# Three selective-scan layers, then a state-space mixer and routed expert feed-forward

A Trainium2 kernel in raw Bass, and a series of changes to it. Each change is traced through the code, then its result is given.

Each layer walks over groups of 372 columns, and `layer_bodies` gives every engine the same list of group bodies. SP loads `xT`, stores `dx` and `parts`, and broadcasts rows into the ring `u`; the tensor engine spreads delta into the `db` slots and forms the projections, the scalar engine takes exponentials and copies `prep`, the vector engine scans, and Pool multiplies `u` by `Bt`. Work for the next group is threaded through the current body, so `xT`, `stk`, `Bt` and `Cst` are double buffered. After the last layer the columns are reloaded into `h3` and `mix_steps` runs the state-space mixer and the expert feed-forward chunk by chunk. All order between engines and DMAs comes from explicit semaphores; most thresholds are computed from the running group number `G(at)` or, in the mixer, from the chunk number.

## The inputs

The reference program's inputs, by name, type and shape:

~~~text
x: float32 [128, 375, 64]
L0_tok_A_log: float32 [3, 64, 64]
L0_tok_D: float32 [3, 64]
L0_tok_W_dbc: float32 [3, 129, 64]
L0_tok_W_dt: float32 [3, 64, 1]
L0_tok_b_dt: float32 [3, 64]
L0_attn_Lambda_re: float32 [64]
L0_attn_Lambda_im: float32 [64]
L0_attn_B: float32 [64, 64, 2]
L0_attn_C: float32 [64, 64, 2]
L0_attn_D: float32 [64]
L0_attn_log_step: float32 [64, 1]
L0_ffn_router_w: float32 [32, 64]
L0_ffn_router_b: float32 [32]
L0_ffn_W1: float32 [32, 64, 16]
L0_ffn_b1: float32 [32, 16]
L0_ffn_W2: float32 [32, 16, 64]
L0_ffn_b2: float32 [32, 64]
~~~

## The kernel

This version passes the check below. Parts that the changes do not touch are left out, as marked.

~~~python
import concourse.bass as bass
from concourse import mybir
from contextlib import ExitStack
FP32 = mybir.dt.float32
BF16 = mybir.dt.bfloat16
ALU = mybir.AluOpType
ACT = mybir.ActivationFunctionType
D = 64
NS = 64
P = 128
LAYERS = 3
LENGTHS = (372, 186, 93)
W0 = 372
PAIR = 2 * W0
BANK = 512
PAIRS = D // 2
TILES_G = 4
TPAIRS = PAIRS // TILES_G
EPT = D // TILES_G
SLOTS = 3
CHUNK = 2
CHUNKS = PAIRS // CHUNK
HALVES = 2
PRODS = CHUNKS // HALVES
RING = 4
PARTS = 3
QR = P // TILES_G
TB = 16
CG = 4
KB = 6
FILLS = KB // 2
COLS_Z = KB * CG * TB
T3 = LENGTHS[2]
SEQS = W0 // T3
TOK = 124
NTOK = W0 // TOK
E_FFN, H_FFN = 32, 16
EXP_PER_TILE = P // H_FFN
TILES = E_FFN // EXP_PER_TILE
COLD = -1e30
TWO_PI = 6.283185307179586
# ... lines 42 to 44 left out
ROUND = 12582912.0
PI_LO = 3.1415925
EXPS_ON_JOINT_TABLE = 6
def known_below(n, limit):
    return isinstance(n, int) and n < limit
def tower(nc, io, hs, out_dram, n_batch):
# ... lines 51 to 55 left out
    def G(at):
        l, g = at
        return gbase[l] + g
    ctx = ExitStack()
    with ctx:
        def sb(name, shape, dt=FP32):
            return ctx.enter_context(nc.sbuf_tensor(name, shape, dt))
        def ps(name, n):
            return ctx.enter_context(nc.psum_tensor(name, [P, n], FP32))
        def sem(name):
            return ctx.enter_context(nc.semaphore(name))
# ... lines 67 to 96 left out
        prep = ps("prep_bank", BANK)
        dx_d = [nc.dram_tensor(f"dx_rows{i}", (P, W0), FP32, kind="Internal").ap() for i in range(2)]
        parts_d = nc.dram_tensor("delta_parts", (PARTS, P, W0), BF16, kind="Internal").ap()
        y_d = nc.dram_tensor("y_rows", (KB, TB, 2 * CG, D), FP32, kind="Internal").ap()
        s_first, s_const, s_cast, s_dout, s_zero = sem("first_constants_loaded"), sem("constants_loaded"), sem("spread_cast"), sem("d_out_ready"), sem("zeros_set")
        s_aexp, s_aneg = sem("a_exp"), sem("a_neg_ready")
        s_x0, s_x, s_xP = sem("first_x_loaded"), sem("x_loaded"), sem("x_reloaded")
        s_item, s_read = sem("item_written"), sem("item_read")
        s_abs, s_w, s_one, s_ln = sem("abs_done"), sem("w_done"), sem("one_done"), sem("ln_done")
        s_delta, s_dx, s_neg = sem("delta_summed"), sem("dx_done"), sem("neg_eye_ready")
        s_hi, s_rest, s_mid, s_rest2, s_lo = (sem("delta_hi"), sem("rest_summed"), sem("delta_mid"),
                                              sem("rest_of_rest_summed"), sem("delta_lo"))
        s_dxd, s_pd, s_stk = sem("dx_stored"), sem("parts_stored"), sem("stack_loaded")
        s_bc = [sem(f"broadcast{i}_loaded") for i in range(RING)]
        s_arg, s_dec, s_scan, s_u = sem("decay_args"), sem("decay_done"), sem("scan_done"), sem("u_done")
        s_z, s_zev = sem("z_written"), sem("z_read")
        s_diag, s_yT, s_Y, s_post, s_store = (sem("y_rows_stored"), sem("yT_loaded"), sem("Y_written"),
                                              sem("y_out_done"), sem("h_stored"))
        chunks = groups[-1]
        h3 = z_flat[0]
# ... lines 117 to 139 left out
        bank_o = prep[:, 0:W0]
        last_fills = [zb, bank_xb, bank_vb]
        DEC = tables[:, 0:W0]
        T1R, T1I, COS, NSIN = [tables[:, W0 + i * T3:W0 + (i + 1) * T3] for i in range(4)]
        times, ang, red, kk, half_sin, tt0, tt1 = [z_flat[1][:, i * T3:(i + 1) * T3] for i in range(7)]
        s5c, col = z_flat[1][:, 700:703], z_flat[1][:, 704:728]
        m_h3 = [sem(f"m_h{i}_loaded") for i in range(3)]
        m_load, m_small, m_expand = sem("m_weights_loaded"), sem("m_small_loaded"), sem("m_expand_cast")
        m_tab, m_acol, m_abig, m_chain, m_tables = (sem("m_tables_step"), sem("m_cols_exp"), sem("m_sins"),
                                                    sem("m_dve_chain"), sem("m_tables_done"))
        m_set = sem("m_consts_set")
        A = {n: sem("A_" + n) for n in ("xc", "sq", "var", "log", "rstd", "u", "bu", "du", "prod", "w", "z", "qpool", "qdve", "turned", "y", "h")}
        B = {n: sem("B_" + n) for n in ("xc", "sq", "var", "log", "rstd", "u", "logits", "pick", "coldT", "copied",
                                        "hid", "relu", "down", "fin", "out")}
        N_WEIGHTS, N_SMALL = 15, 2
        def chunk(c):
            return h3[:, bass.ds(c * W0, W0)]
        def stage(i, lag):
            if isinstance(i, int) and not 0 <= i - lag < chunks:
                return None
            return i - lag
        def mix_steps(eng, steps, body):
            for i in steps:
                if isinstance(i, int):
                    body(i % 2, i)
                else:
                    with eng.Fori(2, chunks // 2 - 1) as k:
                        for half in range(2):
                            body(half, 2 * k + half)
        FIRST_STEPS, OTHER_STEPS = (0, 1), (2, 3, None, *range(chunks - 2, chunks + 4))
        block = ctx.enter_context(nc.Block())
        N_FIRST, N_CONST = 3, 8
        def x_is_loaded(n):
            return (s_x, 16 * n) if n else (s_x0, 16)
        def pair_slot(turn, p):
            return db[(turn + p) % SLOTS][:, BANK - W0:BANK + W0]
        def source(at):
            l, g = at
            return (io["x"] if l == 0 else hs[l - 1])[:, bass.ds(g * W0, W0)]
        def layer_bodies(eng, body):
            def group(l, g):
                n = groups[l]
                here = (l, g)
                if isinstance(g, int) and g < 2:
                    prev = (l, g - 1) if g else ((l - 1, groups[l - 1] - 1) if l else None)
                    before = (l - 1, groups[l - 1] - 2 + g) if l else None
                else:
                    prev, before = (l, g - 1), (l, g - 2)
                if isinstance(g, int) and g == n - 1:
                    after = (l + 1, 0) if l + 1 < LAYERS else None
                else:
                    after = (l, g + 1)
                return here, prev, before, after
            def turn(l, g):
                return PAIRS * (gbase[l] + g) % SLOTS
            for l in range(LAYERS):
                n = groups[l]
                for g in range(n):
                    body(g % 2, turn(l, g), *group(l, g))
        LAST = (LAYERS - 1, groups[-1] - 1)
        BEFORE_LAST = (LAYERS - 1, groups[-1] - 2)
        @block.sync
        def _(sp):
            def load_x(at, buf):
                l, g = at
                n = G(at)
                if not known_below(n, 2):
                    sp.wait_ge(s_read, 3 * (n - 1))
                if l:
                    sp.wait_ge(s_store, 16 * (gbase[l - 1] + 2 * g + 2))
                sp.dma_start(xT[buf][:, :], source(at)).then_inc(s_x if n else s_x0, 16)
            def store_dx(at, buf):
                sp.wait_ge(s_dx, G(at) + 1)
                sp.dma_start(dx_d[buf], dx[:, :]).then_inc(s_dxd, 16)
            def store_parts(at):
                sp.wait_ge(s_lo, G(at) + 1)
                sp.dma_start(parts_d.rearrange("c p t -> p c t"), parts[:, :, :]).then_inc(s_pd, 16)
            def load_stack(at, buf):
                n = G(at)
                sp.wait_ge(s_pd, 16 * (n + 1))
                src = parts_d.rearrange("c (r q) t -> (c r) q t", q=TILES_G)
                sp.dma_start(stk[buf][0:PARTS * QR, :, :], src).then_inc(s_stk, 16)
            def broadcast(at, buf, c):
                n = G(at)
                prod, half = divmod(c, HALVES)
                if c == 0:
                    sp.wait_ge(s_dxd, 16 * (n + 1))
                if not known_below(n, 1) or prod >= RING:
                    sp.wait_ge(s_scan, PAIRS * n + CHUNK * (c + 1 - HALVES * RING))
                rows = dx_d[buf].rearrange("(b c e) t -> b c (e t)", b=2, e=2 * CHUNK)
                for b in range(2):
                    src = rows[b, c:c + 1, :].broadcast_to([NS, CHUNK * PAIR])
                    dst = u[prod % RING][b:P:2, half * CHUNK * PAIR:(half + 1) * CHUNK * PAIR]
                    sp.dma_start(dst, src).then_inc(s_bc[prod % RING], 16)
            def diagonal(at, buf, t):
                n = G(at)
                if t == 0:
                    sp.wait_ge(s_zev, FILLS * TILES_G * (n + 1))
                src = z_sb[buf][t:P:TB, :, t, :]
                dst = y_d.rearrange("k t j e -> t j k e")[t]
                sp.dma_start(dst, src).then_inc(s_diag, 16)
            def load_yT(at):
                n = G(at)
                sp.wait_ge(s_diag, 16 * TB * (n + 1))
                sp.dma_start(yT[:, :, :], y_d.rearrange("k t (g b) e -> (t g) k (b e)", b=2)).then_inc(s_yT, 16)
            def reload_x(at):
                n = G(at)
                if not known_below(n, 1):
                    sp.wait_ge(s_post, n)
                sp.dma_start(xP[:, :], source(at)).then_inc(s_xP, 16)
            def store_h(at):
                l, g = at
                n = W0 // 2 if pair_mean[l] else W0
                sp.wait_ge(s_post, G(at) + 1)
                sp.dma_start(hs[l][:, bass.ds(g * n, n)], y_out[:, 0:n]).then_inc(s_store, 16)
            def body(half, turn, here, prev, before, after):
                for c in range(CHUNKS):
                    broadcast(here, half, c)
                    if c == 0:
                        store_parts(here)
                    if c == 2:
                        load_stack(here, half)
                    if c == 4 and after and after != (0, 1):
                        load_x(after, 1 - half)
                    if c == 7 and before:
                        store_h(before)
                    if c == 8 and prev:
                        reload_x(prev)
                    if 10 <= c < 15 and prev:
                        for t in range((0, 3, 7, 10, 13)[c - 10], (3, 7, 10, 13, 16)[c - 10]):
                            diagonal(prev, 1 - half, t)
                    if c == 13 and after:
                        store_dx(after, 1 - half)
                    if c == 15 and prev:
                        load_yT(prev)
            first = (0, 0)
            sp.dma_start(s5c, io["s5c"]).then_inc(m_small, 16)
            sp.dma_start(times, io["times"]).then_inc(m_small, 16)
            load_x(first, 0)
            sp.dma_start(wdt[:, :, :], io["wdt"].rearrange("l p m -> p l m")).then_inc(s_first, 16)
            sp.dma_start(cols[:, :], io["cols"]).then_inc(s_first, 16)
            sp.dma_start(eye[:, :], io["ident"]).then_inc(s_first, 16)
            for dst, src in ((wB, io["wB"]), (wC, io["wC"]), (a_log, io["a_log"]), (d_diag, io["d_diag"])):
                sp.dma_start(dst[:, :, :], src.rearrange("l p m -> p l m")).then_inc(s_const, 16)
            sp.dma_start(own[:, :], io["own"]).then_inc(s_const, 16)
            sp.dma_start(tmap[:, :], io["tmap"]).then_inc(s_const, 16)
            for i in range(2):
                sp.dma_start(hT[i][:, 0:EPT * P // 2], io["spread"][:, i * EPT * P // 2:(i + 1) * EPT * P // 2]).then_inc(s_const, 16)
            load_x((0, 1), 1)
            store_dx(first, 0)
            layer_bodies(sp, body)
            scans = PAIRS * G(LAST)
            sp.wait_ge(s_scan, scans + 3 * PAIRS // 4)
            for dst, name in ((center_w, "center_w"), (mean_w, "mean_w"), (b_re, "b_re"), (b_im, "b_im"), (s5_diag, "s5_diag"),
                              (c_re, "c_re"), (c_im, "c_im"), (rw, "rw"), (rb, "rb"), (rev, "rev"), (expand_f, "expand"),
                              (b2, "b2"), (b1, "b1"), (w1, "w1"), (w2, "w2")):
                sp.dma_start(dst, io[name]).then_inc(m_load, 16)
            first, last = 2, chunks - 2
            sp.wait_ge(s_diag, 16 * TB * G(LAST))
            sp.wait_ge(s_store, 16 * G(BEFORE_LAST))
            for at, end in ((0, first), (first, last)):
                sp.dma_start(h3[:, at * W0:end * W0], hs[-1][:, at * W0:end * W0]).then_inc(m_h3[at > 0], 16)
            store_h(BEFORE_LAST)
            reload_x(LAST)
            for t in range(TB):
                diagonal(LAST, 1, t)
            load_yT(LAST)
            store_h(LAST)
            sp.wait_ge(s_store, 16 * gbase[LAYERS])
            sp.dma_start(h3[:, last * W0:chunks * W0], hs[-1][:, last * W0:]).then_inc(m_h3[2], 16)
            with sp.Fori(0, chunks) as c:
                sp.wait_ge(B["fin"], c + 1)
                sp.dma_start(out_dram[:, bass.ds(c * W0, W0)], fin).then_inc(B["out"], 16)
            sp.wait_ge(B["out"], 16 * chunks)
        @block.tensor
        def _(pe):
            pe.wait_ge(s_first, 16 * N_FIRST)
            pe.wait_ge(s_zero, 5)
            def spread_delta(at, buf, turn, p):
                l, _ = at
                n = G(at)
                T = LENGTHS[l]
                if p == 0:
                    pe.wait_ge(s_stk, 16 * (n + 1))
                if p >= SLOTS or not known_below(n, 1):
                    pe.wait_ge(s_scan, PAIRS * n + p - SLOTS + 1)
                q, i = divmod(p, TPAIRS)
                slot = pair_slot(turn, p).rearrange("p (e s t) -> p e s t", e=2, t=T)
                src = stk[buf][0:PARTS * QR, :, :].rearrange("p r (s t) -> p r s t", t=T)
                for e in range(2):
                    er = 2 * i + e
                    nc.tensor.matmul(slot[:, e, :, 1:], spread[0:PARTS * QR, TILES_G * q + er // TILES_G, :],
                                     src[:, er % TILES_G, :, 1:], start=True, stop=True).then_inc(s_arg, 1)
            def fill(at, buf, q, i, bank):
                n = G(at)
                f = FILLS * (TILES_G * n + q) + i
# ... lines 336 to 341 left out
                for kk in range(2):
                    for g in range(CG):
                        t0 = TB * (CG * (2 * i + kk) + g)
                        h = hT[q % 2][:, t0:t0 + EPT * W0].rearrange("p (e t) -> p e t", t=W0)[:, :, 0:TB]
                        last = nc.tensor.matmul(bank[TB * 2 * g:TB * 2 * (g + 1), kk * EPT * TB:(kk + 1) * EPT * TB],
                                                Cst[buf][:, CG * (2 * i + kk) + g, :, :], h,
                                                start=True, stop=True, tile_position=(0, 2 * TB * g))
                last.then_inc(s_z, 1)
            def keep_busy(at, buf, q):
                if q or not known_below(G(at), 1):
                    pe.wait_ge(s_zev, FILLS * (TILES_G * G(at) + q))
                for _ in range(3):
                    nc.tensor.matmul(zb[:, 0:W0], spread[0:PARTS * QR, 0, :], stk[buf][0:PARTS * QR, 0, :],
                                     start=True, stop=True)
            def keep_busy_in_prep(at, buf, before):
                pe.wait_ge(s_post, G(before) + 1)
                for _ in range(3):
                    nc.tensor.matmul(prep[:, 0:W0], spread[0:PARTS * QR, 0, :], stk[buf][0:PARTS * QR, 0, :],
                                     start=True, stop=True)
            def item(at, buf, i):
                l, _ = at
                n = G(at)
                if i == 0:
                    pe.wait_ge(*x_is_loaded(n))
                    if not known_below(n, 3):
                        pe.wait_ge(s_post, n - 2)
                    elif n:
                        pe.wait_ge(s_read, 3 * n)
                elif i == 1:
                    pe.wait_ge(s_lo, n + 1)
                else:
                    pe.wait_ge(s_read, 3 * n + 2)
# ... lines 374 to 390 left out
            def take_off(at, i):
                n = G(at)
                if i == 0:
                    pe.wait_ge(s_hi, n + 1)
                    pe.wait_ge(s_dx, n + 1)
                else:
                    pe.wait_ge(s_mid, n + 1)
                nc.tensor.matmul(prep[:, 0:W0], eye[:, :], delta[:, :], start=True, stop=False)
                for j in range(i + 1):
                    last = nc.tensor.matmul(prep[:, 0:W0], neg_eye[:, :], parts[:, j, :], start=False, stop=(j == i))
                last.then_inc((s_rest, s_rest2)[i], 1)
            def times_D(at, after):
                l, _ = at
                pe.wait_ge(s_xP, 16 * (G(at) + 1))
                if after:
                    pe.wait_ge(s_read, 3 * (G(after) + 1))
# ... lines 407 to 410 left out
                else:
                    nc.tensor.matmul(prep[:, 0:W0], d_diag[:, l, :], xP[:, :], start=True, stop=False)
            def to_channels(at, part):
                l, _ = at
                n = G(at)
# ... lines 416 to 423 left out
                if part == 2:
                    last.then_inc(s_Y, 1)
            def body(half, turn, here, prev, before, after):
                for p in range(PAIRS):
                    spread_delta(here, half, turn, p)
                    q, i = divmod(p, TPAIRS)
                    if i in (2, 4, 6):
                        if q:
                            fill(here, half, q - 1, i // 2 - 1, zb)
                        elif prev:
                            fill(prev, 1 - half, TILES_G - 1, i // 2 - 1, zb)
                    if p in (8, 16, 24, 25) or p == 1 and prev:
                        keep_busy(here, half, -1 if p == 1 else q - 1)
                    if after and p in (0, 17, 19):
                        item(after, 1 - half, (0, 17, 19).index(p))
                    if after and p in (5, 7, 9):
                        sum_delta(after, (5, 7, 9).index(p))
                    if after and p in (13, 15):
                        take_off(after, (13, 15).index(p))
                    if prev and p == 23:
                        times_D(prev, after)
                    if prev and p in (25, 27, 29):
                        to_channels(prev, (25, 27, 29).index(p))
                    if prev and p == 31:
                        keep_busy_in_prep(here, half, prev)
# ... lines 449 to 461 left out
            def last_fill(i):
                fill(LAST, 1, TILES_G - 1, i, last_fills[i])
            def mm(dst, wt, src, start=True, stop=True):
                return nc.tensor.matmul(dst, wt, src, start=start, stop=stop)
            def center(s, c, dst):
                if s is A:
                    if not known_below(c, 1):
                        pe.wait_ge(A["prod"], 4 * c)
                    if isinstance(c, int) and c in (0, 2, chunks - 2):
                        pe.wait_ge(m_h3[(0, 2, chunks - 2).index(c)], 16)
                else:
                    pe.wait_ge(A["h"], c + 1)
                    if not known_below(c, 1):
                        pe.wait_ge(B["pick"], 5 * c - 3)
                mm(dst, center_w, chunk(c)).then_inc(s["xc"], 1)
            def variance(s, c, dst, sq):
                pe.wait_ge(s["sq"], c + 1)
                if s is B and not known_below(c, 1):
                    pe.wait_ge(B["copied"], 2 * c)
                mm(dst, mean_w, sq).then_inc(s["var"], 1)
            def drive(c):
                pe.wait_ge(A["u"], c + 1)
                mm(bank_v, b_re, uA)
                mm(bank_x, b_im, uA).then_inc(A["bu"], 1)
            def open_y(c):
                if not known_below(c, 1):
                    pe.wait_ge(A["h"], c)
                mm(bank_y, s5_diag, uA, stop=False).then_inc(A["du"], 1)
            def output(c):
                pe.wait_ge(A["turned"], 2 * c + 2)
                mm(bank_y, c_re, re, start=False, stop=False)
                mm(bank_y, c_im, nim, start=False).then_inc(A["y"], 1)
            def route(half, c):
                pe.wait_ge(B["u"], c + 1)
                n = 2 * E_FFN
                mm(bank_xb[0:TOK, 0:n * NTOK], ones_row[0:1, 0:TOK], rb, stop=False)
                for j in range(NTOK):
                    last = mm(bank_xb[0:TOK, n * j:n * (j + 1)], uB[half][:, TOK * j:TOK * (j + 1)], rw,
                              start=False, stop=(j == NTOK - 1))
                last.then_inc(B["logits"], 1)
            def turn(c):
                pe.wait_ge(B["pick"], 5 * c + 5)
                for j in range(NTOK):
                    last = nc.tensor.transpose(bank_vb[:, TOK * j:TOK * (j + 1)],
                                               cold_rows[0:TOK, P * j:P * (j + 1)], eye[0:TOK, 0:TOK])
                last.then_inc(B["coldT"], 1)
            def up(half, c, k):
                if k or not known_below(c, 1):
# ... lines 510 to 521 left out
            def open_o(c):
                pe.wait_ge(B["copied"], 2 * c + 2)
                if not known_below(c, 1):
                    pe.wait_ge(B["fin"], c)
                mm(bank_o, b2, hot, stop=False)
            def down(c, k):
                pe.wait_ge(B["relu"], 2 * (TILES * c + k + 1))
                for b in range(2):
                    last = nc.tensor.matmul(bank_o[D * b:D * (b + 1), :], w2[:, D * k:D * (k + 1)], hid[k % 2][b],
                                            start=False, stop=(k == TILES - 1), tile_position=(0, D * b))
                last.then_inc(B["down"], 1)
# ... lines 533 to 584 left out
        def _(act):
# ... lines 586 to 595 left out
            def decay(at, turn, p):
                l, g = at
                T = LENGTHS[l]
# ... lines 599 to 610 left out
                last.then_inc(s_dec, 1)
            def read_z(at, buf, q, i, bank):
                n = G(at)
                act.wait_ge(s_z, FILLS * (TILES_G * n + q) + i + 1)
                if q == 0 and i == 0 and not known_below(n, 2):
                    act.wait_ge(s_diag, 16 * TB * (n - 1))
                src = bank.rearrange("p (k e t) -> p k t e", k=2, e=EPT)
                nc.scalar.copy(z_sb[buf][:, 2 * i:2 * i + 2, :, q * EPT:(q + 1) * EPT], src).then_inc(s_zev, 1)
            def absolute(at):
                l, _ = at
                act.wait_ge(s_item, 3 * G(at) + 1)
                sc, bi = cols[:, 2 * l:2 * l + 1], cols[:, 2 * l + 1:2 * l + 2]
                nc.scalar.activation(t_abs[:, :], prep[:, 0:W0], ACT.Abs, scale=sc, bias=bi).then_inc(s_abs, 1)
            def positive(at):
                l, _ = at
                if not known_below(G(at), 1):
                    act.wait_ge(s_delta, G(at))
                sc, bi = cols[:, 2 * l:2 * l + 1], cols[:, 2 * l + 1:2 * l + 2]
                nc.scalar.activation(t_relu[:, :], prep[:, 0:W0], ACT.Relu, scale=sc, bias=bi).then_inc(s_read, 1)
            def take_B(at, buf):
                n = G(at)
                act.wait_ge(s_item, 3 * n + 2)
                if not known_below(n, 2):
                    act.wait_ge(s_u, PRODS * (n - 1))
                nc.scalar.copy(Bt[buf][:, :], prep[:, 0:W0]).then_inc(s_read, 1)
            def take_C(at, buf, b):
                n = G(at)
                if b == 0:
                    act.wait_ge(s_item, 3 * n + 3)
                    if not known_below(n, 2):
                        act.wait_ge(s_z, FILLS * TILES_G * (n - 1))
                ins = nc.scalar.activation(Cst[buf][:, :, b, :], prep[:, 0:COLS_Z].rearrange("p (k t) -> p k t", t=TB),
                                           ACT.Identity, scale=own[:, b:b + 1])
                if b == 1:
                    ins.then_inc(s_read, 1)
            def decayed(at):
                act.wait_ge(s_abs, G(at) + 1)
                if not known_below(G(at), 1):
                    act.wait_ge(s_delta, G(at))
                nc.scalar.activation(t_w[:, :], t_abs[:, :], ACT.Exp, scale=-1.0).then_inc(s_w, 1)
            def one_plus(at):
                act.wait_ge(s_w, G(at) + 1)
                nc.scalar.activation(t_one[:, :], t_w[:, :], ACT.Identity, scale=-1.0, bias=minus[:, 0:1]).then_inc(s_one, 1)
            def logarithm(at):
                act.wait_ge(s_w, G(at) + 1)
                nc.scalar.activation(t_ln[:, :], t_w[:, :], ACT.Ln, bias=1.0).then_inc(s_ln, 1)
            def high(at):
                n = G(at)
                act.wait_ge(s_delta, n + 1)
                if not known_below(n, 1):
                    act.wait_ge(s_pd, 16 * n)
                nc.scalar.copy(delta[:, :], prep[:, 0:W0])
                nc.scalar.copy(parts[:, 0, :], prep[:, 0:W0]).then_inc(s_hi, 1)
            def middle(at):
                act.wait_ge(s_rest, G(at) + 1)
                nc.scalar.copy(parts[:, 1, :], prep[:, 0:W0]).then_inc(s_mid, 1)
            def low(at):
                act.wait_ge(s_rest2, G(at) + 1)
                nc.scalar.copy(parts[:, 2, :], prep[:, 0:W0]).then_inc(s_lo, 1)
            def post(at):
                l, _ = at
                n = G(at)
                act.wait_ge(s_Y, n + 1)
                if not known_below(n, 1):
                    act.wait_ge(s_store, 16 * n)
                w = W0 // 2 if pair_mean[l] else W0
                nc.scalar.copy(y_out[:, 0:w], prep[:, 0:w]).then_inc(s_post, 1)
            def body(half, turn, here, prev, before, after):
                for p in range(PAIRS):
                    decay(here, turn, p)
                    q, i = divmod(p, TPAIRS)
                    if i in (2, 4, 6):
                        if q:
                            read_z(here, half, q - 1, i // 2 - 1, zb[:, :])
                        elif prev:
                            read_z(prev, 1 - half, TILES_G - 1, i // 2 - 1, zb[:, :])
                    if prev and p == 29:
                        post(prev)
                    if not after:
                        continue
                    if p == 0:
                        absolute(after)
                    if p == 1:
                        positive(after)
                    if p == 3:
                        decayed(after)
                    if p == 5:
                        one_plus(after)
                    if p == 7:
                        logarithm(after)
                    if p == 9:
                        high(after)
                    if p == 13:
                        middle(after)
                    if p == 15:
                        low(after)
                    if p == 17:
                        take_B(after, 1 - half)
                    if p in (19, 21):
                        take_C(after, 1 - half, (19, 21).index(p))
# ... lines 711 to 716 left out
            act.wait_ge(m_tab, 2)
            nc.scalar.activation(NSIN, red, ACT.Sin, scale=-1.0).then_inc(m_abig, 1)
            nc.scalar.activation(half_sin, red, ACT.Sin, scale=0.5).then_inc(m_abig, 1)
            nc.scalar.add_instruction(mybir.InstLoadActFuncSet(
                name=nc.get_next_instruction_name(), engine=mybir.EngineType.Activation, ins=[], outs=[],
                act_func_set_id=EXPS_ON_JOINT_TABLE))
            high(first)
            middle(first)
            low(first)
            act.wait_ge(s_const, 16 * N_CONST)
            take_B(first, 0)
            nc.scalar.activation(a_log[:, :, :], a_log[:, :, :], ACT.Exp).then_inc(s_aexp, 1)
            act.wait_ge(s_aexp, 1)
            nc.scalar.mul(a_neg[:, :, :], a_log[:, :, :], -1.0).then_inc(s_aneg, 1)
            for l in range(LAYERS):
                last = nc.scalar.mul(d_diag[:, l, :], d_diag[:, l, :], 0.5 if pair_mean[l] else 1.0)
            last.then_inc(s_dout, 1)
            take_C(first, 0, 0)
            take_C(first, 0, 1)
            act.wait_ge(s_aneg, 1)
            layer_bodies(act, body)
            def square(s, c, xc, sq):
                act.wait_ge(s["xc"], c + 1)
                nc.scalar.activation(sq, xc, ACT.Square).then_inc(s["sq"], 1)
            def inverse_std(s, c, src, log, dst):
                act.wait_ge(s["var"], c + 1)
                nc.scalar.activation(log, src, ACT.Ln, bias=eps).then_inc(s["log"], 1)
                act.wait_ge(s["log"], c + 1)
                nc.scalar.activation(dst, log, ACT.Exp, scale=-0.5).then_inc(s["rstd"], 1)
            def copy_cold(c):
                act.wait_ge(B["coldT"], c + 1)
                nc.scalar.copy(coldT, bank_vb[:, 0:W0]).then_inc(B["copied"], 1)
                nc.scalar.activation(hot, bank_vb[:, 0:W0], ACT.Identity, scale=-1.0, bias=1.0).then_inc(B["copied"], 1)
            def rectify(c, k):
                act.wait_ge(B["hid"], TILES * c + k + 1)
                if k >= 2 or not known_below(c, 1):
                    act.wait_ge(B["down"], TILES * c + k - 1)
                for b in range(2):
                    nc.scalar.activation(hid[k % 2][b], bank_h[b], ACT.Relu, bias=b1[:, k:k + 1]).then_inc(B["relu"], 1)
            def step(half, i):
# ... lines 757 to 772 left out
                if e is not None:
                    for k in range(1, TILES):
                        rectify(e, k)
            act.wait_ge(m_load, 16 * N_WEIGHTS)
            act.wait_ge(m_set, 3)
            mix_steps(act, FIRST_STEPS, step)
            nc.scalar.copy(expand, expand_f.rearrange("p (k m) -> p k m", m=P)).then_inc(m_expand, 1)
            post(LAST)
            act.wait_ge(s_pd, 16 * gbase[LAYERS])
            mix_steps(act, OTHER_STEPS, step)
        @block.vector
        def _(dve):
            tt = nc.vector.tensor_tensor
            nc.vector.memset(zero[:, :], 0.0).then_inc(s_zero, 1)
            nc.vector.memset(minus[:, :], -1.0).then_inc(s_zero, 1)
# ... lines 788 to 791 left out
            def scan(at, turn, p):
                n = G(at)
                q, i = divmod(p, TPAIRS)
                if i == 0 and (not known_below(n, 1) or q >= 2):
                    dve.wait_ge(s_z, FILLS * (TILES_G * n + q - 1))
                c, part = divmod(p, HALVES * CHUNK)
                if part == 0:
                    dve.wait_ge(s_u, PRODS * n + c + 1)
                dve.wait_ge(s_dec, PAIRS * n + p + 1)
                nc.vector.tensor_tensor_scan(hT[q % 2][:, i * PAIR:(i + 1) * PAIR], pair_slot(turn, p),
                                             u[c % RING][:, part * PAIR:(part + 1) * PAIR], 0.0,
                                             ALU.mult, ALU.add).then_inc(s_scan, 1)
            def times_x(at, buf):
                n = G(at)
                dve.wait_ge(s_hi, n + 1)
                dve.wait_ge(*x_is_loaded(n))
                if not known_below(n, 1):
                    dve.wait_ge(s_dxd, 16 * n)
                tt(dx[:, :], prep[:, 0:W0], xT[buf][:, :], ALU.mult).then_inc(s_dx, 1)
            def body(half, turn, here, prev, before, after):
                for p in range(PAIRS):
                    scan(here, turn, p)
                    if after and p == 9:
                        times_x(after, 1 - half)
            dve.wait_ge(m_small, 16 * N_SMALL)
            seen = [0]
            def then(ins):
                seen[0] += 1
                ins.then_inc(m_chain, 1)
                dve.wait_ge(m_chain, seen[0])
            ts, stt = nc.vector.tensor_scalar, nc.vector.scalar_tensor_tensor
            def cc(i):
                return col[:, i:i + 1]
            lre, lim = s5c[:, 0:1], s5c[:, 1:2]
            dve.wait_ge(m_acol, 1)
            tt(cc(1), lre, cc(0), ALU.mult).then_inc(m_tab, 1)
            then(tt(cc(2), lim, cc(0), ALU.mult))
            def reduce_angle(a, k, out):
                then(ts(k, a, 1.0 / TWO_PI, ROUND, ALU.mult, ALU.add))
                then(ts(k, k, ROUND, None, ALU.subtract))
                then(stt(out, k, -C1, a, ALU.mult, ALU.add))
                then(stt(out, k, -C2, out, ALU.mult, ALU.add))
                then(stt(out, k, -C3, out, ALU.mult, ALU.add))
# ... lines 835 to 842 left out
            for i in range(2):
                src = hT[i][:, 0:EPT * P // 2].rearrange("p (r m) -> p r m", m=P)
                last = nc.vector.tensor_copy(spread[:, i * EPT // 2:(i + 1) * EPT // 2, :], src)
            last.then_inc(s_cast, 1)
            dve.wait_ge(s_cast, 1)
            times_x((0, 0), 0)
# ... lines 849 to 876 left out
            def seqs(t):
                return t.rearrange("p (s t) -> p s t", s=SEQS)
            def every(t):
                return t.unsqueeze(1).broadcast_to([P, SEQS, T3])
# ... lines 881 to 888 left out
            def add_output(c):
                dve.wait_ge(A["y"], c + 1)
                tt(chunk(c), chunk(c), bank_y, ALU.add).then_inc(A["h"], 1)
            def products(c):
                dve.wait_ge(A["bu"], c + 1)
                if not known_below(c, 1):
                    dve.wait_ge(A["w"], 2 * c)
                for i, (bank, table) in enumerate(((bank_v, T1R), (bank_x, T1I), (bank_v, T1I), (bank_x, T1R))):
                    tt(seqs(pr[i]), seqs(bank), every(table), ALU.mult).then_inc(A["prod"], 1)
            def pick(c):
# ... lines 899 to 902 left out
                def e3(t):
                    return t[0:TOK, 0:2 * NTOK * E_FFN].rearrange("p (j e) -> p j e", e=E_FFN)
                def over(t):
                    return t[0:TOK, :].unsqueeze(2).broadcast_to(shape)
# ... lines 907 to 915 left out
                cold = cold_rows[0:TOK, :].rearrange("p (j e) -> p j e", e=D)[:, :, 0:E_FFN]
                tt(cold, e3(score), over(top2), ALU.not_equal).then_inc(B["pick"], 1)
            def scans(c):
                if not known_below(c, 1):
# ... lines 920 to 924 left out
            def turn_back(c):
                dve.wait_ge(A["z"], 2 * c + 2)
                if not known_below(c, 1):
                    dve.wait_ge(A["turned"], 2 * c)
                tt(seqs(q[2]), seqs(zi), every(NSIN), ALU.mult).then_inc(A["qdve"], 1)
                tt(seqs(q[3]), seqs(zi), every(COS), ALU.mult).then_inc(A["qdve"], 1)
            def finish(c):
                dve.wait_ge(B["down"], TILES * c + TILES)
                if not known_below(c, 1):
                    dve.wait_ge(B["out"], 16 * c)
                stt(fin, bank_o, 0.0, chunk(c), ALU.max, ALU.add).then_inc(B["fin"], 1)
            def step(half, i):
# ... lines 937 to 950 left out
                if b is not None:
                    pick(b)
            dve.wait_ge(m_load, 16 * N_WEIGHTS)
            mix_steps(dve, FIRST_STEPS, step)
            mix_steps(dve, OTHER_STEPS, step)
        @block.gpsimd
        def _(pool):
            tt = nc.gpsimd.tensor_tensor
            def inject(at, buf, c):
                n = G(at)
                slot = c % RING
                pool.wait_ge(s_bc[slot], 32 * HALVES * (PRODS // RING * n + c // RING + 1))
                if c == 0:
                    pool.wait_ge(s_read, 3 * n + 2)
                here = u[slot][:, :].rearrange("p (e t) -> p e t", t=W0)
                tt(here, here, Bt[buf][:, :].unsqueeze(1).broadcast_to([P, 2 * HALVES * CHUNK, W0]), ALU.mult).then_inc(s_u, 1)
            def body(half, turn, here, prev, before, after):
                for c in range(PRODS):
                    inject(here, half, c)
            layer_bodies(pool, body)
            def seqs(t):
                return t.rearrange("p (s t) -> p s t", s=SEQS)
            def every(t):
                return t.unsqueeze(1).broadcast_to([P, SEQS, T3])
            def turn(c):
                pool.wait_ge(A["z"], 2 * c + 1)
                tt(seqs(q[0]), seqs(zr), every(COS), ALU.mult).then_inc(A["qpool"], 1)
                tt(seqs(q[1]), seqs(zr), every(NSIN), ALU.mult).then_inc(A["qpool"], 1)
                if not known_below(c, 1):
                    pool.wait_ge(A["y"], c)
                pool.wait_ge(A["qdve"], 2 * c + 1)
                pool.wait_ge(A["qpool"], 2 * c + 1)
                tt(re, q[0], q[2], ALU.add).then_inc(A["turned"], 1)
                pool.wait_ge(A["qdve"], 2 * c + 2)
                pool.wait_ge(A["qpool"], 2 * c + 2)
                tt(nim, q[1], q[3], ALU.subtract).then_inc(A["turned"], 1)
            def turn_drive(c):
                if not known_below(c, 1):
                    pool.wait_ge(A["z"], 2 * c)
                pool.wait_ge(A["prod"], 4 * c + 2)
                tt(wr, pr[0], pr[1], ALU.subtract).then_inc(A["w"], 1)
                pool.wait_ge(A["prod"], 4 * c + 4)
                tt(wi, pr[2], pr[3], ALU.add).then_inc(A["w"], 1)
            def step(half, i):
                a, y = [stage(i, lag) for lag in range(2)]
                if y is not None:
                    turn(y)
                if a is not None:
                    turn_drive(a)
            pool.wait_ge(m_tables, 1)
            mix_steps(pool, FIRST_STEPS, step)
            mix_steps(pool, OTHER_STEPS, step)
def _lay_out(x):
# ... lines 1004 to 1011 left out
    def per_batch(w, by_b_in=False, by_b_out=False):
        z = np.zeros(w.shape[:-2] + ((2, w.shape[-2]) if by_b_in else (w.shape[-2], 2))
                     + ((2, w.shape[-1]) if by_b_out else (w.shape[-1], 2)), f)
        for b in range(2):
            at = (Ellipsis,) + ((b, slice(None)) if by_b_in else (slice(None), b)) + ((b, slice(None)) if by_b_out else (slice(None), b))
            z[at] = w
        return z.reshape(w.shape[:-2] + (2 * w.shape[-2], 2 * w.shape[-1]))
# ... lines 1019 to 1022 left out
    out["own"] = np.tile(np.eye(2, dtype=f), (NS, 1))
# ... lines 1024 to 1026 left out
    out["cols"] = np.tile(cols.reshape(2 * LAYERS, D).T, (2, 1))
    d_diag = np.zeros((LAYERS, P, P), f)
    d_diag[:, at, at] = np.tile(x["L0_tok_D"], (1, 2))
# ... lines 1030 to 1054 left out
    out["times"] = np.tile(np.arange(T3, dtype=f), (P, 1))
    out["rw"] = per_batch(x["L0_ffn_router_w"].T, by_b_out=True)[order]
    out["rb"] = np.tile(x["L0_ffn_router_b"], 2 * NTOK).reshape(1, -1)
    out["w1"] = np.tile(x["L0_ffn_W1"].transpose(1, 0, 2).reshape(D, TILES * P), (2, 1))
# ... lines 1059 to 1067 left out
    out["rev"] = np.tile(np.arange(E_FFN, 0, -1).astype(f), (P, 2 * NTOK))
    return {k: np.ascontiguousarray(v) for k, v in out.items()}
def build(nc, io, out_dram, n_batch):
    pairs = n_batch // 2
    hs = [nc.dram_tensor(f"h_after{l}", (P, pairs * LENGTHS[min(l + 1, LAYERS - 1)]), FP32, kind="Internal").ap()
          for l in range(LAYERS)]
    tower(nc, io, hs, out_dram, n_batch)
def kernel(**inputs):
# ... lines 1076 to 1081 left out
    io = {k[3:]: nc.dram_tensor(k, v.shape, FP32, kind="ExternalInput").ap() for k, v in arrays.items()}
    out = nc.dram_tensor("out_h", (P, n_batch // 2 * T3), FP32, kind="ExternalOutput").ap()
# ... lines 1084 to 1087 left out
~~~

## The check

Each version is built for the chip and then run in the instruction-level simulator with its race detector on. The run must end, and the outputs must be finite and agree with the reference within bounds. A version can fail by a data race (a PSUM bank conflict among them), a semaphore race, a deadlock, NaN or inf, wrong values, a read of memory that it has not written, or a refusal by the build. The simulator fills memory that was never written with NaN and refuses most reads of bytes that still belong to an earlier tile.

## Change 1, to the kernel above

~~~diff
--- before.py
+++ after.py
@@ -17,6 +17,7 @@
 TILES_G = 4
 TPAIRS = PAIRS // TILES_G
 EPT = D // TILES_G
+ROUND_OF_GROUPS = 6
 SLOTS = 3
 CHUNK = 2
 CHUNKS = PAIRS // CHUNK
@@ -100,7 +101,7 @@
         y_d = nc.dram_tensor("y_rows", (KB, TB, 2 * CG, D), FP32, kind="Internal").ap()
         s_first, s_const, s_cast, s_dout, s_zero = sem("first_constants_loaded"), sem("constants_loaded"), sem("spread_cast"), sem("d_out_ready"), sem("zeros_set")
         s_aexp, s_aneg = sem("a_exp"), sem("a_neg_ready")
-        s_x0, s_x, s_xP = sem("first_x_loaded"), sem("x_loaded"), sem("x_reloaded")
+        s_x, s_xP = sem("x_loaded"), sem("x_reloaded")
         s_item, s_read = sem("item_written"), sem("item_read")
         s_abs, s_w, s_one, s_ln = sem("abs_done"), sem("w_done"), sem("one_done"), sem("ln_done")
         s_delta, s_dx, s_neg = sem("delta_summed"), sem("dx_done"), sem("neg_eye_ready")
@@ -143,8 +144,7 @@
         T1R, T1I, COS, NSIN = [tables[:, W0 + i * T3:W0 + (i + 1) * T3] for i in range(4)]
         times, ang, red, kk, half_sin, tt0, tt1 = [z_flat[1][:, i * T3:(i + 1) * T3] for i in range(7)]
         s5c, col = z_flat[1][:, 700:703], z_flat[1][:, 704:728]
-        m_h3 = [sem(f"m_h{i}_loaded") for i in range(3)]
-        m_load, m_small, m_expand = sem("m_weights_loaded"), sem("m_small_loaded"), sem("m_expand_cast")
+        m_load, m_h3, m_small, m_expand = sem("m_weights_loaded"), sem("m_h_loaded"), sem("m_small_loaded"), sem("m_expand_cast")
         m_tab, m_acol, m_abig, m_chain, m_tables = (sem("m_tables_step"), sem("m_cols_exp"), sem("m_sins"),
                                                     sem("m_dve_chain"), sem("m_tables_done"))
         m_set = sem("m_consts_set")
@@ -169,8 +169,6 @@
         FIRST_STEPS, OTHER_STEPS = (0, 1), (2, 3, None, *range(chunks - 2, chunks + 4))
         block = ctx.enter_context(nc.Block())
         N_FIRST, N_CONST = 3, 8
-        def x_is_loaded(n):
-            return (s_x, 16 * n) if n else (s_x0, 16)
         def pair_slot(turn, p):
             return db[(turn + p) % SLOTS][:, BANK - W0:BANK + W0]
         def source(at):
@@ -207,7 +205,7 @@
                     sp.wait_ge(s_read, 3 * (n - 1))
                 if l:
                     sp.wait_ge(s_store, 16 * (gbase[l - 1] + 2 * g + 2))
-                sp.dma_start(xT[buf][:, :], source(at)).then_inc(s_x if n else s_x0, 16)
+                sp.dma_start(xT[buf][:, :], source(at)).then_inc(s_x, 16)
             def store_dx(at, buf):
                 sp.wait_ge(s_dx, G(at) + 1)
                 sp.dma_start(dx_d[buf], dx[:, :]).then_inc(s_dxd, 16)
@@ -259,7 +257,7 @@
                         store_parts(here)
                     if c == 2:
                         load_stack(here, half)
-                    if c == 4 and after and after != (0, 1):
+                    if c == 4 and after:
                         load_x(after, 1 - half)
                     if c == 7 and before:
                         store_h(before)
@@ -285,7 +283,6 @@
             sp.dma_start(tmap[:, :], io["tmap"]).then_inc(s_const, 16)
             for i in range(2):
                 sp.dma_start(hT[i][:, 0:EPT * P // 2], io["spread"][:, i * EPT * P // 2:(i + 1) * EPT * P // 2]).then_inc(s_const, 16)
-            load_x((0, 1), 1)
             store_dx(first, 0)
             layer_bodies(sp, body)
             scans = PAIRS * G(LAST)
@@ -294,11 +291,10 @@
                               (c_re, "c_re"), (c_im, "c_im"), (rw, "rw"), (rb, "rb"), (rev, "rev"), (expand_f, "expand"),
                               (b2, "b2"), (b1, "b1"), (w1, "w1"), (w2, "w2")):
                 sp.dma_start(dst, io[name]).then_inc(m_load, 16)
-            first, last = 2, chunks - 2
+            first = chunks - 2
             sp.wait_ge(s_diag, 16 * TB * G(LAST))
             sp.wait_ge(s_store, 16 * G(BEFORE_LAST))
-            for at, end in ((0, first), (first, last)):
-                sp.dma_start(h3[:, at * W0:end * W0], hs[-1][:, at * W0:end * W0]).then_inc(m_h3[at > 0], 16)
+            sp.dma_start(h3[:, 0:first * W0], hs[-1][:, 0:first * W0]).then_inc(m_h3, 16)
             store_h(BEFORE_LAST)
             reload_x(LAST)
             for t in range(TB):
@@ -306,7 +302,7 @@
             load_yT(LAST)
             store_h(LAST)
             sp.wait_ge(s_store, 16 * gbase[LAYERS])
-            sp.dma_start(h3[:, last * W0:chunks * W0], hs[-1][:, last * W0:]).then_inc(m_h3[2], 16)
+            sp.dma_start(h3[:, first * W0:chunks * W0], hs[-1][:, first * W0:]).then_inc(m_h3, 16)
             with sp.Fori(0, chunks) as c:
                 sp.wait_ge(B["fin"], c + 1)
                 sp.dma_start(out_dram[:, bass.ds(c * W0, W0)], fin).then_inc(B["out"], 16)
@@ -362,7 +358,7 @@
                 l, _ = at
                 n = G(at)
                 if i == 0:
-                    pe.wait_ge(*x_is_loaded(n))
+                    pe.wait_ge(s_x, 16 * (n + 1))
                     if not known_below(n, 3):
                         pe.wait_ge(s_post, n - 2)
                     elif n:
@@ -467,8 +463,8 @@
                 if s is A:
                     if not known_below(c, 1):
                         pe.wait_ge(A["prod"], 4 * c)
-                    if isinstance(c, int) and c in (0, 2, chunks - 2):
-                        pe.wait_ge(m_h3[(0, 2, chunks - 2).index(c)], 16)
+                    if isinstance(c, int) and c in (0, chunks - 2):
+                        pe.wait_ge(m_h3, 16 if c == 0 else 32)
                 else:
                     pe.wait_ge(A["h"], c + 1)
                     if not known_below(c, 1):
@@ -804,7 +800,7 @@
             def times_x(at, buf):
                 n = G(at)
                 dve.wait_ge(s_hi, n + 1)
-                dve.wait_ge(*x_is_loaded(n))
+                dve.wait_ge(s_x, 16 * (n + 1))
                 if not known_below(n, 1):
                     dve.wait_ge(s_dxd, 16 * n)
                 tt(dx[:, :], prep[:, 0:W0], xT[buf][:, :], ALU.mult).then_inc(s_dx, 1)
~~~

The change replaces `s_x0` with a single `s_x`, moves the load of group `(0, 1)` into the first body, replaces three `m_h3` semaphores with one counter over two loads, and defines `ROUND_OF_GROUPS`. Two things are to be checked: whether each `s_x` threshold is reachable and covers only landed `xT` loads, and whether the `m_h3` thresholds 16 and 32 each identify the `h3` columns about to be read.

`load_x(first, 0)` raises `s_x` to 16. Every later load is issued at `if c == 4 and after:` in the body before its group, so group n's load brings the count to 16 * (n + 1), the value `item` and `times_x` await. Before body n reaches c == 4, `broadcast` at c == 0 waits for `s_dxd` at 16 * (n + 1). That store follows `times_x` of group n, which waited for `s_x` itself, so one `xT` load is in flight at a time. Broadcasts up to c = 4 need `s_scan` of at most PAIRS * n - 6, all from the previous group, and the other waits up to there count work of earlier bodies, of the prologue or of SP's own DMAs, so the load is reachable.

The first `h3` load carries all chunks but two and raises `m_h3` to 16; the second carries the rest and raises it to 32. The second needs `post(LAST)`, which follows `mix_steps(act, FIRST_STEPS, step)`, where `square` waits on `xc`, raised by `center` after its wait for 16. At `chunks - 2` the threshold 32 is the total. Each threshold therefore names its columns.

Verdict: it passes the check.

Result: the version passed the check.

## Change 2, to the kernel above

~~~diff
--- before.py
+++ after.py
@@ -778,7 +778,7 @@
             mix_steps(act, FIRST_STEPS, step)
             nc.scalar.copy(expand, expand_f.rearrange("p (k m) -> p k m", m=P)).then_inc(m_expand, 1)
             post(LAST)
-            act.wait_ge(s_pd, 16 * gbase[LAYERS])
+            act.wait_ge(s_pd, 16 * (gbase[LAYERS] - 1))
             mix_steps(act, OTHER_STEPS, step)
         @block.vector
         def _(dve):
~~~

The change lowers the count of `s_pd` for which the scalar engine waits between `post(LAST)` and `OTHER_STEPS` by one store. Two things are to be checked: whether the last `store_parts` has finished reading `parts` before `OTHER_STEPS` writes any byte it shares, and whether the waits through `s_stk`, `s_arg` and `decay` order the scalar engine after that store.

`store_parts(LAST)` is issued at c == 0 of the last body and carries `s_pd` from 16 * (gbase[LAYERS] - 1) to 16 * gbase[LAYERS]. The lowered wait alone does not cover it. At c == 2 of the same body `load_stack` waits for `16 * (n + 1)`, and n + 1 is gbase[LAYERS] there. That is the sum of all stores, so when SP passes it the last store has read all of `parts`.

The stack load then raises `s_stk` to its own total, and `spread_delta` on the tensor engine awaits that total at p == 0, ahead of its `s_arg` increments. Later in that body, at p == 29, `to_channels(prev, ...)` with part 2 raises `s_Y` to G(LAST). The scalar engine's `post(prev)` at p == 29 waits for `s_Y` at n + 1, the same G(LAST). This printed wait stands before `post(LAST)` and the changed line. Through `s_pd`, `s_stk` and `s_Y`, every scalar-engine write of `OTHER_STEPS` follows the last store, even without the count removed.

Verdict: it passes the check.

Result: the version passed the check.

## Change 3, on top of change 1

~~~diff
--- before.py
+++ after.py
@@ -192,7 +192,13 @@
                 return PAIRS * (gbase[l] + g) % SLOTS
             for l in range(LAYERS):
                 n = groups[l]
-                for g in range(n):
+                first = 2 + (n - 4) % ROUND_OF_GROUPS
+                for g in range(first):
+                    body(g % 2, turn(l, g), *group(l, g))
+                with eng.Fori(0, (n - 2 - first) // ROUND_OF_GROUPS) as k:
+                    for g in range(ROUND_OF_GROUPS):
+                        body(g % 2, turn(l, first + g), *group(l, ROUND_OF_GROUPS * k + (first + g)))
+                for g in range(n - 2, n):
                     body(g % 2, turn(l, g), *group(l, g))
         LAST = (LAYERS - 1, groups[-1] - 1)
         BEFORE_LAST = (LAYERS - 1, groups[-1] - 2)
~~~

The change rolls the middle groups of each layer into a runtime loop of six bodies per iteration, with the first groups and the last two still unrolled. Two things are to be checked: whether `g % 2` and `turn(l, first + g)` give every looped group its right buffers and `db` slots, and whether waits guarded by `known_below` keep their thresholds when `G(at)` is a loop expression.

`first` is 2 + (n - 4) % 6, so n - 2 - first is a multiple of 6 and the loop ends exactly at group n - 3. Group counts are even, since `fill(LAST, 1, ...)` and `prev, 1 - half` need each layer to end in buffer 1; `first` is then even too. Looped group 6k + first + g therefore has parity `g % 2`. Its slot turn differs from `turn(l, first + g)` by PAIRS * 6k = 192k, a multiple of SLOTS = 3. With first at least 2 and the last looped group n - 3, `prev`, `before` and `after` stay in the layer.

For a loop expression `known_below` returns False, so every guarded wait is emitted. Looped groups have G of at least 2, so `after` has at least 3, and limits of 1, 2 and 3 choose the same branches as an integer would. `prev` can be group 1, but `read_z` tests its limit of 2 at q == 0, and its call for `prev` has q = TILES_G - 1. Every threshold is the same formula.

Verdict: it passes the check.

Result: the version passed the check.

## Change 4, on top of change 2

~~~diff
--- before.py
+++ after.py
@@ -107,6 +107,7 @@
         s_hi, s_rest, s_mid, s_rest2, s_lo = (sem("delta_hi"), sem("rest_summed"), sem("delta_mid"),
                                               sem("rest_of_rest_summed"), sem("delta_lo"))
         s_dxd, s_pd, s_stk = sem("dx_stored"), sem("parts_stored"), sem("stack_loaded")
+        s_stk0, s_bc0, s_u0 = sem("first_stack_loaded"), sem("first_broadcast_loaded"), sem("first_half_of_u_done")
         s_bc = [sem(f"broadcast{i}_loaded") for i in range(RING)]
         s_arg, s_dec, s_scan, s_u = sem("decay_args"), sem("decay_done"), sem("scan_done"), sem("u_done")
         s_z, s_zev = sem("z_written"), sem("z_read")
@@ -216,7 +217,7 @@
                 sp.dma_start(parts_d.rearrange("c p t -> p c t"), parts[:, :, :]).then_inc(s_pd, 16)
             def load_stack(at, buf):
                 n = G(at)
-                sp.wait_ge(s_pd, 16 * (n + 1))
+                sp.wait_ge(s_pd, 16 * n)
                 src = parts_d.rearrange("c (r q) t -> (c r) q t", q=TILES_G)
                 sp.dma_start(stk[buf][0:PARTS * QR, :, :], src).then_inc(s_stk, 16)
             def broadcast(at, buf, c):
@@ -230,7 +231,7 @@
                 for b in range(2):
                     src = rows[b, c:c + 1, :].broadcast_to([NS, CHUNK * PAIR])
                     dst = u[prod % RING][b:P:2, half * CHUNK * PAIR:(half + 1) * CHUNK * PAIR]
-                    sp.dma_start(dst, src).then_inc(s_bc[prod % RING], 16)
+                    sp.dma_start(dst, src).then_inc(s_bc[prod % RING] if n or c else s_bc0, 16)
             def diagonal(at, buf, t):
                 n = G(at)
                 if t == 0:
@@ -255,9 +256,9 @@
             def body(half, turn, here, prev, before, after):
                 for c in range(CHUNKS):
                     broadcast(here, half, c)
-                    if c == 0:
+                    if c == 0 and prev:
                         store_parts(here)
-                    if c == 2:
+                    if c == 2 and prev:
                         load_stack(here, half)
                     if c == 4 and after and after != (0, 1):
                         load_x(after, 1 - half)
@@ -320,7 +321,7 @@
                 n = G(at)
                 T = LENGTHS[l]
                 if p == 0:
-                    pe.wait_ge(s_stk, 16 * (n + 1))
+                    pe.wait_ge(*((s_stk, 16 * n) if n else (s_stk0, 16 * PARTS * TILES_G)))
                 if p >= SLOTS or not known_below(n, 1):
                     pe.wait_ge(s_scan, PAIRS * n + p - SLOTS + 1)
                 q, i = divmod(p, TPAIRS)
@@ -657,8 +658,10 @@
             def high(at):
                 n = G(at)
                 act.wait_ge(s_delta, n + 1)
-                if not known_below(n, 1):
-                    act.wait_ge(s_pd, 16 * n)
+                if n == 1:
+                    act.wait_ge(s_stk0, 16 * PARTS * TILES_G)
+                elif n:
+                    act.wait_ge(s_pd, 16 * (n - 1))
                 nc.scalar.copy(delta[:, :], prep[:, 0:W0])
                 nc.scalar.copy(parts[:, 0, :], prep[:, 0:W0]).then_inc(s_hi, 1)
             def middle(at):
@@ -720,9 +723,16 @@
             nc.scalar.add_instruction(mybir.InstLoadActFuncSet(
                 name=nc.get_next_instruction_name(), engine=mybir.EngineType.Activation, ins=[], outs=[],
                 act_func_set_id=EXPS_ON_JOINT_TABLE))
+            def stack_part(c, written):
+                act.wait_ge(written, 1)
+                for i in range(TILES_G):
+                    act.dma_start(stk[0][QR * c:QR * (c + 1), i, :], parts[i:P:TILES_G, c, :]).then_inc(s_stk0, 16)
             high(first)
+            stack_part(0, s_hi)
             middle(first)
+            stack_part(1, s_mid)
             low(first)
+            stack_part(2, s_lo)
             act.wait_ge(s_const, 16 * N_CONST)
             take_B(first, 0)
             nc.scalar.activation(a_log[:, :, :], a_log[:, :, :], ACT.Exp).then_inc(s_aexp, 1)
@@ -795,7 +805,9 @@
                 if i == 0 and (not known_below(n, 1) or q >= 2):
                     dve.wait_ge(s_z, FILLS * (TILES_G * n + q - 1))
                 c, part = divmod(p, HALVES * CHUNK)
-                if part == 0:
+                if n == 0 and p == 0:
+                    dve.wait_ge(s_u0, 1)
+                elif part == 0 or n == 0 and p == CHUNK:
                     dve.wait_ge(s_u, PRODS * n + c + 1)
                 dve.wait_ge(s_dec, PAIRS * n + p + 1)
                 nc.vector.tensor_tensor_scan(hT[q % 2][:, i * PAIR:(i + 1) * PAIR], pair_slot(turn, p),
@@ -959,11 +971,21 @@
             def inject(at, buf, c):
                 n = G(at)
                 slot = c % RING
-                pool.wait_ge(s_bc[slot], 32 * HALVES * (PRODS // RING * n + c // RING + 1))
+                here = u[slot][:, :].rearrange("p (e t) -> p e t", t=W0)
+                def times_B(first, last):
+                    part = here[:, first:last, :]
+                    return tt(part, part, Bt[buf][:, :].unsqueeze(1).broadcast_to([P, last - first, W0]), ALU.mult)
+                landed = 32 * HALVES * (PRODS // RING * n + c // RING + 1) - (32 if slot == 0 else 0)
                 if c == 0:
                     pool.wait_ge(s_read, 3 * n + 2)
-                here = u[slot][:, :].rearrange("p (e t) -> p e t", t=W0)
-                tt(here, here, Bt[buf][:, :].unsqueeze(1).broadcast_to([P, 2 * HALVES * CHUNK, W0]), ALU.mult).then_inc(s_u, 1)
+                if n == 0 and c == 0:
+                    pool.wait_ge(s_bc0, 32)
+                    times_B(0, 2 * CHUNK).then_inc(s_u0, 1)
+                    pool.wait_ge(s_bc[slot], landed)
+                    times_B(2 * CHUNK, 4 * CHUNK).then_inc(s_u, 1)
+                else:
+                    pool.wait_ge(s_bc[slot], landed)
+                    times_B(0, 4 * CHUNK).then_inc(s_u, 1)
             def body(half, turn, here, prev, before, after):
                 for c in range(PRODS):
                     inject(here, half, c)
~~~

The change fills the first group's `stk[0]` from `parts` by scalar-queue DMAs, and splits its first `inject` into halves, with `s_bc0` for broadcast 0 and `s_bc[0]` for broadcast 1. Two things are to be checked: whether `s_bc[0]` reaching 32 can only mean broadcast 1 has landed, and whether `s_stk0` and the shifted `s_pd` and `s_stk` counts guard every reuse of `parts` and `stk`.

In group 0, broadcast 1 sends two transfers of 16 each to `s_bc[0]`, and for n = 0, c = 0 `landed` is 64 - 32 = 32. The next increments of `s_bc[0]` come from broadcast 8, whose prod is 4 and 4 % RING is 0. In front of broadcast 8 SP waits for `s_scan` at CHUNK * (8 + 1 - 8) = 2. Scans 0 and 1 need `s_u0`, which Pool raises before it waits on `s_bc[0]`; the `s_u` wait begins at p == CHUNK.

So SP may issue broadcast 8 while Pool still waits for 32 and broadcast 1 is in flight. As the Trainium skill's DMA page states, increments of a later DMA on a shared semaphore can fill the count for an earlier one. One transfer of each can make 32, and `times_B(2 * CHUNK, 4 * CHUNK)` then multiplies unlanded bytes of `u[0]`.

The second place holds: twelve DMAs give `s_stk0` its 192, and stores start at group 1, matching 16 * n and 16 * (n - 1). The semaphore race on `s_bc[0]` remains.

Verdict: it fails with a semaphore race.

Result: the version failed with a semaphore race.

~~~text
SemaphoreRace: SP (I-87) increments semaphore 130:broadcast0_loaded from 32 to 48 and is not ordered after Pool (I-69980)'s wait for it >= 32, which can be met by SP (I-72) (incremented it to 16), SP (I-73) (incremented it to 32) and also by SP (I-73) (incremented it to 32) and this update: on hardware the wait may pass after either.
~~~

## Change 5, on top of change 2

~~~diff
--- before.py
+++ after.py
@@ -107,6 +107,8 @@
         s_hi, s_rest, s_mid, s_rest2, s_lo = (sem("delta_hi"), sem("rest_summed"), sem("delta_mid"),
                                               sem("rest_of_rest_summed"), sem("delta_lo"))
         s_dxd, s_pd, s_stk = sem("dx_stored"), sem("parts_stored"), sem("stack_loaded")
+        s_stk0, s_u0 = sem("first_stack_loaded"), sem("first_half_of_u_done")
+        s_bc0 = [sem(f"first_broadcast{i}_loaded") for i in range(HALVES)]
         s_bc = [sem(f"broadcast{i}_loaded") for i in range(RING)]
         s_arg, s_dec, s_scan, s_u = sem("decay_args"), sem("decay_done"), sem("scan_done"), sem("u_done")
         s_z, s_zev = sem("z_written"), sem("z_read")
@@ -216,7 +218,7 @@
                 sp.dma_start(parts_d.rearrange("c p t -> p c t"), parts[:, :, :]).then_inc(s_pd, 16)
             def load_stack(at, buf):
                 n = G(at)
-                sp.wait_ge(s_pd, 16 * (n + 1))
+                sp.wait_ge(s_pd, 16 * n)
                 src = parts_d.rearrange("c (r q) t -> (c r) q t", q=TILES_G)
                 sp.dma_start(stk[buf][0:PARTS * QR, :, :], src).then_inc(s_stk, 16)
             def broadcast(at, buf, c):
@@ -230,7 +232,7 @@
                 for b in range(2):
                     src = rows[b, c:c + 1, :].broadcast_to([NS, CHUNK * PAIR])
                     dst = u[prod % RING][b:P:2, half * CHUNK * PAIR:(half + 1) * CHUNK * PAIR]
-                    sp.dma_start(dst, src).then_inc(s_bc[prod % RING], 16)
+                    sp.dma_start(dst, src).then_inc(s_bc[prod % RING] if n or c >= HALVES else s_bc0[c], 16)
             def diagonal(at, buf, t):
                 n = G(at)
                 if t == 0:
@@ -255,9 +257,9 @@
             def body(half, turn, here, prev, before, after):
                 for c in range(CHUNKS):
                     broadcast(here, half, c)
-                    if c == 0:
+                    if c == 0 and prev:
                         store_parts(here)
-                    if c == 2:
+                    if c == 2 and prev:
                         load_stack(here, half)
                     if c == 4 and after and after != (0, 1):
                         load_x(after, 1 - half)
@@ -320,7 +322,7 @@
                 n = G(at)
                 T = LENGTHS[l]
                 if p == 0:
-                    pe.wait_ge(s_stk, 16 * (n + 1))
+                    pe.wait_ge(*((s_stk, 16 * n) if n else (s_stk0, 16 * PARTS * TILES_G)))
                 if p >= SLOTS or not known_below(n, 1):
                     pe.wait_ge(s_scan, PAIRS * n + p - SLOTS + 1)
                 q, i = divmod(p, TPAIRS)
@@ -657,8 +659,10 @@
             def high(at):
                 n = G(at)
                 act.wait_ge(s_delta, n + 1)
-                if not known_below(n, 1):
-                    act.wait_ge(s_pd, 16 * n)
+                if n == 1:
+                    act.wait_ge(s_stk0, 16 * PARTS * TILES_G)
+                elif n:
+                    act.wait_ge(s_pd, 16 * (n - 1))
                 nc.scalar.copy(delta[:, :], prep[:, 0:W0])
                 nc.scalar.copy(parts[:, 0, :], prep[:, 0:W0]).then_inc(s_hi, 1)
             def middle(at):
@@ -720,9 +724,16 @@
             nc.scalar.add_instruction(mybir.InstLoadActFuncSet(
                 name=nc.get_next_instruction_name(), engine=mybir.EngineType.Activation, ins=[], outs=[],
                 act_func_set_id=EXPS_ON_JOINT_TABLE))
+            def stack_part(c, written):
+                act.wait_ge(written, 1)
+                for i in range(TILES_G):
+                    act.dma_start(stk[0][QR * c:QR * (c + 1), i, :], parts[i:P:TILES_G, c, :]).then_inc(s_stk0, 16)
             high(first)
+            stack_part(0, s_hi)
             middle(first)
+            stack_part(1, s_mid)
             low(first)
+            stack_part(2, s_lo)
             act.wait_ge(s_const, 16 * N_CONST)
             take_B(first, 0)
             nc.scalar.activation(a_log[:, :, :], a_log[:, :, :], ACT.Exp).then_inc(s_aexp, 1)
@@ -795,7 +806,9 @@
                 if i == 0 and (not known_below(n, 1) or q >= 2):
                     dve.wait_ge(s_z, FILLS * (TILES_G * n + q - 1))
                 c, part = divmod(p, HALVES * CHUNK)
-                if part == 0:
+                if n == 0 and p == 0:
+                    dve.wait_ge(s_u0, 1)
+                elif part == 0 or n == 0 and p == CHUNK:
                     dve.wait_ge(s_u, PRODS * n + c + 1)
                 dve.wait_ge(s_dec, PAIRS * n + p + 1)
                 nc.vector.tensor_tensor_scan(hT[q % 2][:, i * PAIR:(i + 1) * PAIR], pair_slot(turn, p),
@@ -959,11 +972,21 @@
             def inject(at, buf, c):
                 n = G(at)
                 slot = c % RING
-                pool.wait_ge(s_bc[slot], 32 * HALVES * (PRODS // RING * n + c // RING + 1))
+                here = u[slot][:, :].rearrange("p (e t) -> p e t", t=W0)
+                def times_B(first, last):
+                    part = here[:, first:last, :]
+                    return tt(part, part, Bt[buf][:, :].unsqueeze(1).broadcast_to([P, last - first, W0]), ALU.mult)
+                landed = 32 * HALVES * (PRODS // RING * n + c // RING + 1) - (32 * HALVES if slot == 0 else 0)
                 if c == 0:
                     pool.wait_ge(s_read, 3 * n + 2)
-                here = u[slot][:, :].rearrange("p (e t) -> p e t", t=W0)
-                tt(here, here, Bt[buf][:, :].unsqueeze(1).broadcast_to([P, 2 * HALVES * CHUNK, W0]), ALU.mult).then_inc(s_u, 1)
+                if n == 0 and c == 0:
+                    pool.wait_ge(s_bc0[0], 32)
+                    times_B(0, 2 * CHUNK).then_inc(s_u0, 1)
+                    pool.wait_ge(s_bc0[1], 32)
+                    times_B(2 * CHUNK, 4 * CHUNK).then_inc(s_u, 1)
+                else:
+                    pool.wait_ge(s_bc[slot], landed)
+                    times_B(0, 4 * CHUNK).then_inc(s_u, 1)
             def body(half, turn, here, prev, before, after):
                 for c in range(PRODS):
                     inject(here, half, c)
~~~

The change fills the first group's `stk[0]` from `parts` by scalar-queue DMAs, and splits its first `inject` into halves, each awaiting its own `s_bc0` semaphore. Two things are to be checked: whether the reduced `landed` counts on `s_bc[0]` match the broadcasts that still increment it, and whether `s_stk0` and the shifted `s_pd` and `s_stk` counts guard every reuse of `parts` and `stk`.

Group 0's broadcasts 0 and 1 now raise `s_bc0[0]` and `s_bc0[1]`, two transfers and 32 each, and Pool awaits each total. `s_bc[0]` then receives 64 from prod 4 of group 0 and 128 per later group. For n = 0, c = 4, `landed` is 64 * 2 - 64 = 64; for n >= 1 it is 128n at c = 0 and 128n + 64 at c = 4, the exact sums. Broadcast 0 of group 1 waits for `s_scan` at 18, and scan 16 needs the fifth `s_u`, so it follows Pool's wait for 64.

Three `stack_part` calls issue four DMAs each, so `s_stk0` totals 192 = 16 * PARTS * TILES_G. The tensor engine awaits it for group 0, and `high` for group 1 before rewriting `parts`. Stores begin at group 1, so store n brings `s_pd` to 16 * n for `load_stack`, and `high` needs 16 * (n - 1). A reload of `stk` follows `s_lo`, hence `take_off` in the preceding body, behind all reads of that buffer two groups earlier.

Verdict: it passes the check.

Result: the version passed the check.

## Change 6, on top of change 3

~~~diff
--- before.py
+++ after.py
@@ -289,6 +289,7 @@
             sp.dma_start(tmap[:, :], io["tmap"]).then_inc(s_const, 16)
             for i in range(2):
                 sp.dma_start(hT[i][:, 0:EPT * P // 2], io["spread"][:, i * EPT * P // 2:(i + 1) * EPT * P // 2]).then_inc(s_const, 16)
+            load_x((0, 1), 1)
             store_dx(first, 0)
             layer_bodies(sp, body)
             scans = PAIRS * G(LAST)
~~~

The change adds `load_x((0, 1), 1)` before `store_dx(first, 0)` in the sync prologue and leaves the load at `c == 4` as it is. Two things are to be checked: whether `s_x` at `16 * (n + 1)` means that the load of group `n` has landed, and whether every write of `xT[1]` is ordered against the reads in `item` and `times_x`.

`load_x(first, 0)` takes `s_x` to 16 and the new prologue load takes it to 32. Body 0 still has `if c == 4 and after:`, with `after` equal to (0, 1), so the same group is loaded into `xT[1]` again and takes `s_x` to 48. `item` and `times_x` for n = 1 need `s_x` at 32, which the prologue pair meets.

In body 0 the tensor engine passes `s_stk` after SP's c == 2 and enters `item(after, 1 - half, ...)`, which reads `xT[1]` after `s_x` at 32 and `s_read` at 3. SP meanwhile goes on to c == 4, where `known_below(n, 2)` removes the `s_read` wait. No line orders the repeated write against that read, so they race.

The repeat carries identical columns, but the count stays one load ahead: group 2 awaits 48 while its own load reaches 64, so `xT[0]` can be read unlanded. The prologue pair also shares `s_x`.

Verdict: it fails with a data race.

Result: the version failed with a data race.

~~~text
RaceCondition: Single-core race (core 0)
READ(xT1) without proper synchronization with prior op WRITE(xT1) that updates x_loaded to 48, but this READ only waited on x_loaded >= 32. The prior op is SDMA packets on HWDGE queue of SP (qSPDynamicHW) engines 0,1,2,3,4,5,6,7,8,9,10,11,12,13,14,15 (#28 on engine 0).
Prior Instruction I-84 :  SP DMACopy out=[dt.float32@xT1_set:[[372, 128], [1, 372]]] in=[dt.float32@in_x_set+372:[[23808, 128], [1, 372]]] queue=qSPDynamicHW mode=Copy oob_is_err=True cce_op=AluOpType.bypass single_packet=False ant_dge_precooked=True  update:S[x_loaded]+=16
[cut]
~~~
